# A change to a kernel

A Trainium2 kernel in raw Bass. Each change is traced through the code before it is run; then its result is given, and at the end why.

## The inputs

From the reference program:

~~~python
kernel_name = 'mk_conv_preact_d4_conv_nchw256_r4_baff97'
~~~

The reference program's inputs, by name, type and shape:

~~~text
x: float32 [32, 64, 28, 28]
L0_conv_fc1_w: float32 [16, 64]
L0_conv_fc2_w: float32 [256, 16]
L0_conv_fc2_b: float32 [256]
L0_conv_weight: float32 [4, 64, 64, 3, 3]
L1_conv_weight: float32 [64, 64, 3, 3]
L1_conv_w_scale: float32 [4]
L1_conv_ps_scale_p: float32 [4]
L1_conv_ps_scale_n: float32 [4]
L3_conv_w_proj: float32 [192, 64]
L3_conv_b_proj: float32 [192]
L3_conv_gn_w: float32 [64]
L3_conv_gn_b: float32 [64]
L3_conv_w_out: float32 [64, 64]
L3_conv_b_out: float32 [64]
~~~

## The kernel

This version passes the check below. Parts that the changes do not touch are left out, as marked.

~~~python
from contextlib import ExitStack
import numpy as np
import concourse.bass as bass
from concourse import mybir
B, C, H, W = 32, 64, 28, 28
T = H * W
NP = B // 2
HC = H // 2
CH = HC * W
BANK = 512
HID, KEXP = 16, 4
NG, GC = 4, 16
HP, WP = H + 2, W + 2
FLAT = HP * WP - 2
NH, DK = 4, 16
TT = 4 * W
NT = T // TT
# ... lines 18 to 24 left out
MAGIC = 1.5 * 2.0**23
SPS_RANGE = 2.0**14
QN, QP, QW = -128.0, 127.0, 3.0
F32, BF16, F16 = mybir.dt.float32, mybir.dt.bfloat16, mybir.dt.float16
# ... lines 29 to 31 left out
FIELDS = [
    ("fold", 64), ("l1_sw", NG), ("l1_sps", NG), ("l1_sign", 1), ("l1_sps_all", 2 * NG),
    ("ident", 128), ("dct", TT), ("fc1", 2 * HID), ("fc2", KEXP * 128), ("fc2_b", KEXP),
# ... lines 35 to 44 left out
W0_COLS = KEXP * C * 9
W1_ROWS = GC * 3 * 2
W1_COLS = NG * 3 * 128
ROWS_HM, ROWS_L, ROWS_ALL = DK * 6, DK * 7, DK * 7 + 2
def build(nc, x_in, params, w0_in, w1_in, out, q_dram, k_dram, neg_dram):
    ctx = ExitStack()
    with ctx:
        def sb(name, shape, dt=F32):
            return ctx.enter_context(nc.sbuf_tensor(name, shape, dt))
        def sem(name):
            return ctx.enter_context(nc.semaphore(name))
        x = sb("x", [128, NP, T])
        par = sb("par", [128, PARAMS])
        def P(name, rows=128):
            return par[0:rows, AT[name][0]:AT[name][1]]
        bn4 = sb("bn4", [128, 4, 2, 6])
        mv = sb("mv", [128, NP, 2])
# ... lines 62 to 64 left out
        magic = sb("magic", [128, 1])
        gmean = sb("gmean", [128, NP])
        grstd = sb("grstd", [128, NP])
# ... lines 68 to 73 left out
        scale3 = sb("scale3", [128, NP])
# ... lines 75 to 77 left out
        cut = [0]
        def part(shape, dt=F32):
            n = int(np.prod(shape[1:])) * mybir.dt.size(dt) // 4
            a = arena[0:shape[0], cut[0]:cut[0] + n]
            cut[0] += n
            assert cut[0] <= ARENA, cut[0]
            if dt is not F32:
                a = a.bitcast(dt)
            names = " ".join("abcde"[:len(shape) - 1])
            if len(shape) > 2:
                a = a.rearrange(f"p ({names}) -> p {names}", **dict(zip("abcde", shape[1:])))
            return a
        w0 = part([128, KEXP, 9 * C])
        agg = [part([128, 9, C]) for _ in range(2)]
        tap_w = [part([128, 9, C]) for _ in range(2)]
        PAD = HP * WP + 4
        pads = [part([128, PAD]) for _ in range(2)]
        pooled = part([128, NP])
        hid = part([2 * HID, NP])
        logit = part([128, NP, KEXP])
        lmax = part([128, NP])
        prob = part([128, NP, KEXP])
# ... lines 100 to 106 stand in the diff
        inv_sw = part([128, NG])
        ratio = part([128, NG])
        sps = part([128, NG])
        sps_rest = part([128, NG])
        sps_abs = part([128, 2 * NG])
# ... lines 112 to 114 left out
        sps_part = part([128, 2, NG], F16)
        sdiag = part([128, 2, NG, C], F16)
        capped = part([128, T], F16)
        quant = [part([128, NG, T], F16) for _ in range(4)]
# ... lines 119 to 127 stand in the diff
        xs = part([128, T])
        q32 = part([128, T])
        k32 = part([128, T])
        rest = part([128, T])
        q_parts = part([128, 3, T], BF16)
        k_parts = part([128, 3, T], BF16)
        assert cut[0] <= l2_from
        mx = [part([128, 2, NM]) for _ in range(2)]
        mx_all = part([128, NM])
        negm = part([NM, 2, 128], BF16)
        probs = [part([TT, NH, CH]) for _ in range(2)]
        heads = [part([128, T]) for _ in range(4)]
        den_packed = part([NH * DEN_ROWS, T // DEN_ROWS])
        den_row = part([NH, T])
        den = part([128, T])
        proj = part([128, T])
        gate = part([128, T])
# ... lines 145 to 156 left out
        s_w1 = sem("s_w1")
# ... lines 158 to 162 left out
        s_var = sem("s_var")
        s_root = sem("s_root")
        s_l0v = sem("s_l0v")
# ... lines 166 to 171 stand in the diff
        s_mixed = sem("s_mixed")
# ... lines 173 to 179 stand in the diff
        s_hi = sem("s_hi")
        s_split = sem("s_split")
        s_shift = [sem(f"s_shift{n}") for n in range(2)]
        s_psum1 = sem("s_psum1")
        s_round = sem("s_round")
        s_quant = sem("s_quant")
        s_sum = sem("s_sum")
        s_sumx = sem("s_sumx")
        s_xn2 = sem("s_xn2")
        s_t2 = [sem(f"s_t2_{k}") for k in range(4)]
        s_e2 = {k: sem(f"s_e2_{k}") for k in (0, 1, 2)}
# ... lines 191 to 210 left out
        s_affine = sem("s_affine")
# ... lines 212 to 244 left out
        def at_ring(s, what):
            return len(FIRST) + sum(len(list(ring(t))) for t in range(s)) + list(ring(s)).index(what)
# ... lines 247 to 249 left out
        U_ACC0 = 2 * (NT - 1) + 3
# ... lines 251 to 266 left out
        def stacked(n):
            return 16 * STACK_DMAS * n
        def n_pool(s):
# ... lines 270 to 283 stand in the diff
            for s in range(B):
                step(s)
        def stack(eng, done, to, im, of):
            for part in range(3):
                rows = slice(part * 3 * DK, min((part + 1) * 3 * DK, ROWS_L))
                if of == 0 and part < 2:
                    src = q_dram[:, part:part + 1, im].to_broadcast([DK, 3, NH * T])
# ... lines 291 to 302 left out
        def _(sp):
            sp.dma_start(par[:, 0:PARAMS_L1], params[:, 0:PARAMS_L1]).then_inc(s_par_l1, 16)
            out_dram = out.rearrange("(n i) c h w -> (i c) n (h w)", i=2)
            for q in range(4):
# ... lines 307 to 310 left out
                if q == 0:
                    sp.dma_start(par[:, PARAMS_L1:PARAMS], params[:, PARAMS_L1:PARAMS]).then_inc(s_par, 16)
                    sp.dma_start(w0[:, :, :].rearrange("p k n -> p (k n)"), w0_in).then_inc(s_w0, 16)
            sp.dma_start(w1_raw.rearrange("p g y n -> p (g y n)"), w1_in).then_inc(s_w1, 16)
# ... lines 315 to 327 stand in the diff
            def stack_step(im, s, of):
                stack(sp, s_stack[im], (qs, ks)[of][(s + 3) % 4], im, of)
            def minus_max(n, s):
                sp.wait_ge(s_mf, nth_t(s + 1) + 1)
# ... lines 332 to 337 left out
                sp.dma_start(rows[:, :, QT * 128:T],
# ... lines 339 to 361 left out
            def fan_out(s):
                sp.wait_ge(s_row, 16 * s)
                for h in range(NH):
                    sp.dma_start(den[2 * DK * h:2 * DK * h + DK, :],
                                 den_row[h:h + 1, :].unsqueeze(1).to_broadcast([1, DK, T])).then_inc(s_den, 16)
# ... lines 367 to 406 left out
        def _(pool):
            chain = [0]
            def link(ins):
# ... lines 410 to 429 stand in the diff
                    split1[p % 2][:, 1, :].rearrange("p (y x) -> p y x", y=HP)[:, 1:1 + H, 1:1 + W],
                    xn1[:, :].rearrange("p (y x) -> p y x", y=H),
                    split1[p % 2][:, 0, :].rearrange("p (y x) -> p y x", y=HP)[:, 1:1 + H, 1:1 + W],
                    ALU.subtract).then_inc(s_split, 1)
# ... lines 434 to 442 left out
            def split(n, k0, dma_done):
                for k, (full, to) in enumerate(((q32, q_parts), (k32, k_parts))):
# ... lines 445 to 450 left out
                    nc.gpsimd.tensor_tensor(rest[:, :], full[:, :], to[:, 0, :], ALU.subtract).then_inc(s_pool, 1)
# ... lines 452 to 454 left out
                    nc.gpsimd.tensor_tensor(to[:, 2, :], rest[:, :], to[:, 1, :], ALU.subtract).then_inc(s_pool, 1)
                    pool.wait_ge(s_pool, n(4 * k + 4))
            def add_xs(p):
                nc.gpsimd.tensor_tensor(xp(p), xp(p), xs[:, :], ALU.add).then_inc(s_pool, 1)
# ... lines 459 to 467 left out
            nc.gpsimd.memset(den[:, :], 1.0).then_inc(s_ones, 1)
            def divide(img, n):
                a = heads[img % 4][:, :]
# ... lines 471 to 477 stand in the diff
                if has_qk(s):
                    p = (s + 3) // 2
                    pool.wait_ge(s_xs, n_qk(s) + 1)
# ... lines 481 to 493 left out
            def out_step(n, k, p):
                pool.wait_ge(s_gate, k)
                nc.gpsimd.tensor_tensor(xp(p), xp(p), proj[:, :], ALU.add).then_inc(s_pool, 1)
                nc.gpsimd.tensor_tensor(gate[:, :], proj[:, :], gate[:, :], ALU.mult).then_inc(s_pool, 1)
                pool.wait_ge(s_pool, n(2))
                nc.gpsimd.tensor_tensor(xp(p), xp(p), gate[:, :], ALU.add).then_inc(s_done, 1)
            l3_steps(l3_pool)
        @block.scalar
        def _(act):
            def roots(name):
                act.wait_ge(s_var, nth_stats(name))
                a, b = STATS[name]
                nc.scalar.activation(root[:, a:b], tot[:, a:b], ACT.Sqrt).then_inc(s_root, 1)
            def pad(p):
# ... lines 508 to 510 left out
                nc.scalar.activation(
                    pads[p % 2][:, 0:HP * WP].rearrange("p (y x) -> p y x", y=HP)[:, 1:1 + H, 1:1 + W],
                    xp(p).rearrange("p (y x) -> p y x", y=H), ACT.Identity,
                    bias=col(shift0, p), scale=col(grstd, p)).then_inc(s_pad, 1)
            def exponentials(g):
                act.wait_ge(s_l0v, 4 * (g + 1))
                a, b = STATS["0" + GROUPS[g]]
# ... lines 518 to 525 stand in the diff
                    rows = slice(im * C, (im + 1) * C)
                    for k, (t0, t1) in enumerate(((0, 8), (8, 9))):
                        last = nc.scalar.activation(
                            tap_w[p % 2][rows, t0:t1, :].rearrange("p t n -> p (t n)"),
                            ps[rows, W_BANKS[im][k], 0:(t1 - t0) * C], ACT.Copy)
# ... lines 531 to 540 left out
                if p == 0:
                    roots("0b")
                if p == 4:
                    roots("0c")
# ... lines 545 to 551 stand in the diff
                if p >= 2:
                    for n in range(2):
                        act.wait_ge(s_shift[n], 32 * NG * (p - 1))
                nc.scalar.activation(
                    split1[p % 2][:, 0, :].rearrange("p (y x) -> p y x", y=HP)[:, 1:1 + H, 1:1 + W],
                    xn1[:, :].rearrange("p (y x) -> p y x", y=H), ACT.Copy).then_inc(s_hi, 1)
            roots("0a")
            act.wait_ge(s_init, 1)
            pad(0)
# ... lines 561 to 563 left out
                first_expert(p)
            for p in range(NP):
                l0(p)
# ... lines 567 to 572 stand in the diff
                    nc.scalar.activation(halves(rounded[u % 4]), two(2 * (u % 2)), ACT.Identity,
# ... lines 574 to 581 stand in the diff
                if p == 14:
                    roots("2a")
            quantise(NP - 1)
            def copy2(k, to, q):
                act.wait_ge(s_t2[k], q + 1)
                for b, (t0, t1) in enumerate(((0, 4), (4, NT))):
                    nc.scalar.activation(
                        to[q % 2][:, t0:t1, :].rearrange("p t n -> p (t n)"),
                        ps[0:TT, 2 * k + b, 0:(t1 - t0) * 128], ACT.Copy).then_inc(s_e2[k], 1)
            def rows2(q):
# ... lines 592 to 594 left out
                for b, (t0, t1) in enumerate(((0, 4), (4, NT))):
                    nc.scalar.activation(
                        row_dct[q % 2].rearrange("p (v y) -> p y v", y=H)[:, 4 * t0:4 * t1, :],
                        ps[:, 2 + b, 0:(t1 - t0) * TT].rearrange("p (y v) -> p y v", v=W),
                        ACT.Copy).then_inc(s_e2[1], 1)
            def l2(p):
# ... lines 601 to 606 left out
                if p in PRODUCTS:
# ... lines 608 to 610 left out
                    if PRODUCTS[p] == "q":
# ... lines 612 to 614 left out
                    elif PRODUCTS[p] == "k":
                        if n > 1:
                            act.wait_ge(s_pool, 9)
                        take_k(n, 0)
                    else:
                        act.wait_ge(s_ones, 1)
# ... lines 621 to 634 stand in the diff
                                     scale=DK**0.5).then_inc(s_taken, 1)
            def take_k(n, place):
                act.wait_ge(s_s, n + 1)
                nc.scalar.activation(halves(k32), two(2 * place), ACT.Identity, bias=P("bk"),
                                     scale=1.0).then_inc(s_taken, 1)
            def take_v(n, place, a, b):
                act.wait_ge(s_s, n + 1)
                for k, (t0, t1) in enumerate(((0, 4), (4, NT))):
                    src = ps[0:TT, 2 * place + k, 0:(t1 - t0) * 128].rearrange(
                        "p (t i h d) -> p i t h d", i=2, h=NH, d=DK)
                    for im, to in enumerate((a, b)):
                        last = nc.scalar.activation(to[:, t0:t1, :, 0:DK], src[:, im], ACT.Copy)
                last.then_inc(s_taken, 1)
            def take_out(n, place):
                act.wait_ge(s_s, n + 1)
                nc.scalar.activation(halves(proj), two(2 * place), ACT.Identity, bias=half_b_out[:, 0:1],
                                     scale=0.5).then_inc(s_taken, 1)
                act.wait_ge(s_taken, n + 1)
                nc.scalar.activation(gate[:, :], proj[:, :], ACT.Tanh).then_inc(s_gate, 1)
            def take_heads(img, c, pv):
                act.wait_ge(s_pv, pv)
                nc.scalar.activation(heads[img % 4][:, c * CH:(c + 1) * CH], ps[:, BANK_ACC, 0:CH],
                                     ACT.Copy).then_inc(s_acc, 1)
            for p in range(NP + 2):
                l2(p)
            def l3(s):
                for what in ring(s):
                    n = at_ring(s, what)
                    place = at_ring(s, what) % 2
                    if what == "q":
                        act.wait_ge(s_pool, n_pool(s))
                        take_q(n, place)
                    elif what == "k":
                        take_k(n, place)
                    elif what == "v":
                        take_v(n, place, vs[(s + 2) % 4], vs[(s + 3) % 4])
                    elif what == "out":
# ... lines 672 to 674 left out
                    else:
                        w, pair = divmod(what, 2)
                        act.wait_ge(s_s, n + 1)
                        if s >= 1 or w >= 2:
                            act.wait_ge(s_pv, NW * s + w - 1)
                        nc.scalar.activation(probs[w % 2][:, 2 * pair:2 * pair + 2, :],
# ... lines 681 to 690 stand in the diff
            take_heads(B - 1, 1, NW * B)
            act.wait_ge(s_done, NP - 1)
            n = at_ring(B - 1, NU - 1) + 1
            take_out(n, n % 2)
        @block.tensor
        def _(pe):
            def fc1(g):
                pe.wait_ge(s_l0v, 4 * g + 1)
                a, b = STATS["0" + GROUPS[g]]
                nc.tensor.matmul(ps[0:2 * HID, 7, 128:128 + b - a], P("fc1"), pooled[:, a:b],
                                 start=True, stop=True).then_inc(s_l0t, 1)
            def fc2(g):
                pe.wait_ge(s_l0v, 4 * g + 2)
                a, b = STATS["0" + GROUPS[g]]
                for k in range(KEXP):
                    at = 256 + k * (b - a)
                    last = nc.tensor.matmul(ps[:, 7, at:at + b - a], P("fc2", 2 * HID)[:, k * 128:(k + 1) * 128],
# ... lines 708 to 710 left out
            for im in range(2):
                last = nc.tensor.matmul(ps[im * C:(im + 1) * C, 6, 0:1], P("w_out"), P("bv"), start=True, stop=True)
            last.then_inc(s_bias, 1)
# ... lines 714 to 720 stand in the diff
                    pe.wait_ge(s_l0v, 3)
                if p - 1 in FC1_PAIR:
                    pe.wait_ge(s_l0v, 4 * FC1_PAIR[p - 1] + 2)
                if p - 1 in FC2_PAIR:
                    pe.wait_ge(s_l0v, 4 * FC2_PAIR[p - 1] + 3)
                for tap in range(9):
                    for im in range(2):
                        rows = slice(im * C, (im + 1) * C)
                        n = tap % 8 * C
                        last = nc.tensor.matmul(ps[rows, W_BANKS[im][tap // 8], n:n + C], agg[p % 2][rows, tap, :],
                                                P("ident")[rows, im * C:(im + 1) * C], start=True, stop=True)
                last.then_inc(s_aggt, 1)
            def l0(p):
# ... lines 734 to 743 left out
                for tap in range(9):
                    y, dx = divmod(tap, 3)
                    for im in range(2):
                        rows = slice(im * C, (im + 1) * C)
                        for c in range(2):
                            at = (y + c * HC) * WP + dx
                            rhs = pads[p % 2][rows, at:at + HC * WP].rearrange("p (y x) -> p y x", x=WP)[:, :, 0:W]
# ... lines 751 to 758 left out
            for p in range(NP):
                l0(p)
            pe.wait_ge(s_w1q, 1)
            def l1_conv(p, u):
                im, g = divmod(u, NG)
                if g == 0:
                    pe.wait_ge(s_shift[im], 32 * NG * (p + 1))
                if 8 * p + u >= 2:
                    pe.wait_ge(s_round, 8 * p + u - 1)
                elif u == 1:
                    pe.wait_ge(s_added, 3 * (NP - 1))
# ... lines 770 to 776 stand in the diff
                last.then_inc(s_psum1, 1)
            def l1_sum(p, first, end):
                bank = 4 + 2 * (p % 2)
# ... lines 780 to 785 left out
                for k in range(first, end):
                    c, n = divmod(k, 2 * NG)
                    g, half = divmod(n, 2)
                    for im in range(2):
                        last = nc.tensor.matmul(
                            ps[im * C:(im + 1) * C, bank + c, 0:CH], sdiag[:, half, g, :],
                            quant[2 * (p % 2) + im][:, g, c * CH:(c + 1) * CH],
                            start=(n == 0), stop=(n == 2 * NG - 1), tile_position=(0, im * C))
                if end == SUM_STEPS:
                    last.then_inc(s_sum, 1)
            SUM_STEPS = 4 * NG
            SUM_AT = {3: (0, 3), 4: (3, 6), 5: (6, 9), 6: (9, 12), 7: (12, SUM_STEPS)}
            def l1(p):
                for u in range(2 * NG):
# ... lines 800 to 804 left out
            def step2(k, q):
                b = q % 2
                if k == 0:
# ... lines 808 to 810 left out
                    else:
                        pe.wait_ge(s_e2[0], 2 * q)
                        pe.wait_ge(s_taken, n_product(q))
                elif k == 1:
                    pe.wait_ge(s_e2[0], 2 * q + 2)
                    if q >= 1:
                        pe.wait_ge(s_e2[1], 2 * q)
                elif k == 2:
                    pe.wait_ge(s_e2[1], 2 * q + 2)
                    if q == 0:
                        pe.wait_ge(s_sumx, NP)
                    else:
                        pe.wait_ge(s_e2[2], 2 * q)
                else:
                    pe.wait_ge(s_e2[2], 2 * q + 2)
                    if q >= 1:
                        pe.wait_ge(s_v2, 2 * q)
                for t in range(NT):
                    bank, n = 2 * k + t // 4, t % 4
                    if k % 2 == 0:
                        src = (xn2 if k == 0 else row_dct)[b][:, t * TT:(t + 1) * TT]
                        last = nc.tensor.transpose(ps[0:TT, bank, n * 128:(n + 1) * 128], src, P("ident"))
                    else:
                        src = (x_t if k == 1 else row_t)[b][:, t, :]
                        last = nc.tensor.matmul(ps[:, bank, n * TT:(n + 1) * TT], src, P("dct", TT),
                                                start=True, stop=True)
                last.then_inc(s_t2[k], 1)
            def l2(p):
                for k in range(4):
                    if k == 3 and p in PRODUCTS:
                        product(p)
                    if 0 <= p - k < NP:
# ... lines 843 to 849 stand in the diff
                    v_product(0)
                else:
                    qk_product("w" + PRODUCTS[p], 0)
# ... lines 853 to 862 left out
            def max_chunk(m, c):
# ... lines 864 to 870 left out
                else:
                    for h in range(NH):
                        last = nc.tensor.matmul(ps[32 * h:32 * (h + 1), bank, 0:CH], q[0:ROWS_L, h, T - 32:T],
# ... lines 874 to 879 left out
            def max_t(img):
                bank = free_bank(nth_t(img))
                pe.wait_ge(s_mx, img + 1)
                nc.tensor.transpose(ps[0:NM, bank, 0:128], mx_all[:, :], P("ident")).then_inc(s_m, 1)
            def qk_product(name, place, halfway=lambda: None):
                for c in range(2):
                    if c == 1:
                        halfway()
                    last = columns(ps[:, 2 * place + c, 0:CH], 128, P(name), xs[:, c * CH:(c + 1) * CH])
                last.then_inc(s_s, 1)
            def v_product(place, halfway=lambda: None):
                for t in range(NT):
                    if t == NT // 2:
                        halfway()
                    last = columns(ps[:, 2 * place + t // 4, (t % 4) * 128:(t % 4 + 1) * 128], TT,
                                   xs[:, t * TT:(t + 1) * TT], P("wv"))
                last.then_inc(s_s, 1)
            def out_product(place, img, halfway=lambda: None):
                for c in range(2):
                    if c == 1:
                        halfway()
                    for im in range(2):
                        for at in range(0, C, 32):
                            last = nc.tensor.matmul(ps[im * C + at:im * C + at + 32, 2 * place + c, 0:CH],
                                                    P("w_out")[:, at:at + 32],
# ... lines 905 to 907 left out
            def scores(s, u, place):
                w, pair = divmod(u, 2)
                c, jt = divmod(w, NT)
# ... lines 911 to 929 left out
            pe.wait_ge(s_e2[2], 2 * NP)
# ... lines 931 to 939 left out
            pe.wait_ge(s_e2[1], 2 * NP)
            def l3(s):
                def weigh_now(u):
# ... lines 943 to 945 left out
                    elif w is not None and w >= 0:
                        if w == 0 and s >= 1 or w == NT:
                            pe.wait_ge(s_acc, 2 * s + w // NT)
# ... lines 949 to 994 left out
        def _(dve):
            v = nc.vector
            chain = [0]
            def link(ins):
                chain[0] += 1
                ins.then_inc(s_dve, 1)
                dve.wait_ge(s_dve, chain[0])
            def stats(p):
# ... lines 1003 to 1005 left out
                link(v.bn_aggr(mv[:, p, :], bn4[:, p % 4, :, :].rearrange("p a b -> p (a b)")))
            def flat(a, span):
                return a[:, span[0]:span[1], :].rearrange("p a b -> p (a b)")
            def group_front(name, source, gm):
                span = STATS[name]
                n = slice(*span)
                link(v.stream_shuffle(flat(swapped, span), flat(source, span), [k ^ 1 for k in range(32)]))
                v.tensor_tensor(flat(both, span), flat(source, span), flat(swapped, span), ALU.add)
                link(v.tensor_tensor(dev[:, n], source[:, n, 0], swapped[:, n, 0], ALU.subtract))
                v.tensor_scalar(gm[:, n], both[:, n, 0], 0.5, None, ALU.mult)
                link(v.scalar_tensor_tensor(tmp[:, n], dev[:, n], 0.25, dev[:, n], ALU.mult, ALU.mult))
                link(v.scalar_tensor_tensor(tot[:, n], both[:, n, 1], 0.5, tmp[:, n], ALU.mult, ALU.add))
                v.tensor_scalar(tot[:, n], tot[:, n], EPS, None, ALU.add).then_inc(s_var, 1)
            def group_back(name, gr):
                n = slice(*STATS[name])
                dve.wait_ge(s_root, nth_stats(name))
                link(v.reciprocal(tmp[:, n], root[:, n]))
                link(v.tensor_tensor(tmp[:, n], tmp[:, n], tot[:, n], ALU.mult))
                link(v.tensor_tensor(tmp[:, n], tmp[:, n], root[:, n], ALU.add))
                link(v.tensor_scalar(tmp[:, n], tmp[:, n], 0.5, None, ALU.mult))
                link(v.reciprocal(gr[:, n], tmp[:, n]))
            def normalise(to, p, like=None):
                src = xp(p) if like is None else like(xp(p))
                return v.tensor_scalar(to, src, col(gmean, p), col(grstd, p), ALU.subtract, ALU.mult)
            for b in pads:
                last = v.memset(b[:, :], 0.0)
# ... lines 1032 to 1038 stand in the diff
            link(v.tensor_tensor(sps_abs[:, :], sps_abs[:, :], P("l1_sps_all"), ALU.max))
            link(v.tensor_reduce(sps_top[:, :], sps_abs[:, :], AX.X, ALU.max))
            v.tensor_scalar(sps_back[:, :], sps_top[:, :], 1.0 / SPS_RANGE, None, ALU.mult)
            link(v.reciprocal(sps_unit[:, :], sps_top[:, :]))
            link(v.tensor_scalar(sps[:, :], sps[:, :], sps_unit[:, 0:1], SPS_RANGE, ALU.mult, ALU.mult))
            for k in range(2):
                link(v.tensor_copy(sps_part[:, k, :], sps[:, :]))
                link(v.tensor_tensor(sps[:, :], sps[:, :], sps_part[:, k, :], ALU.subtract))
                link(v.tensor_copy(sps_rest[:, :], sps_part[:, k, :]))
                for g in range(NG):
                    last = v.tensor_scalar(sdiag[:, k, g, :], P("fold"), sps_rest[:, g:g + 1], None, ALU.mult)
# ... lines 1050 to 1053 left out
            def pool_inputs(g):
                n = slice(*STATS["0" + GROUPS[g]])
                v.scalar_tensor_tensor(pooled[:, n], dev[:, n], 0.5, grstd[:, n], ALU.mult, ALU.mult
                                       ).then_inc(s_l0v, 1)
                link(v.tensor_tensor(shift0[:, n], gmean[:, n], grstd[:, n], ALU.mult))
                v.tensor_scalar(shift0[:, n], shift0[:, n], -1.0, None, ALU.mult).then_inc(s_mixed, 1)
# ... lines 1060 to 1064 left out
            def logits(g):
# ... lines 1066 to 1068 left out
                for k in range(KEXP):
                    at = 256 + k * size
                    last = v.tensor_scalar(logit[:, n, k], ps[:, 7, at:at + size], P("fc2_b")[:, k:k + 1],
                                           1.0 / HID**0.5, ALU.add, ALU.mult)
# ... lines 1073 to 1075 left out
                v.tensor_tensor(logit[:, n, :], logit[:, n, :],
                                lmax[:, n].unsqueeze(2).to_broadcast([128, size, KEXP]), ALU.subtract
                                ).then_inc(s_l0v, 1)
            def shares(g):
                n = slice(*STATS["0" + GROUPS[g]])
                dve.wait_ge(s_l0s, g + 1)
                link(v.tensor_reduce(lmax[:, n], prob[:, n, :], AX.X, ALU.add))
                link(v.reciprocal(lmax[:, n], lmax[:, n]))
                v.tensor_tensor(prob[:, n, :], prob[:, n, :],
                                lmax[:, n].unsqueeze(2).to_broadcast([128, n.stop - n.start, KEXP]), ALU.mult
# ... lines 1086 to 1088 left out
            group_front("0a", mv, gmean)
            dve.wait_ge(s_par, 16)
            v.tensor_scalar(q_bias[:, :], P("bq"), DK**0.5, None, ALU.mult)
            dve.wait_ge(s_bias, 1)
            v.tensor_scalar(half_b_out[:, :], ps[:, 6, 0:1], P("b_out"), 0.5, ALU.add, ALU.mult).then_inc(s_init, 1)
            group_back("0a", grstd)
# ... lines 1095 to 1098 left out
            def mix(p):
                a = agg[p % 2].rearrange("p t i -> p (t i)")
                dve.wait_ge(s_first, p + 1)
                for k in range(1, KEXP):
                    last = v.scalar_tensor_tensor(a, w0[:, k, :], prob[:, p, k:k + 1], a, ALU.mult, ALU.add)
                    if k < KEXP - 1:
                        link(last)
                last.then_inc(s_agg, 1)
# ... lines 1107 to 1112 stand in the diff
            def l0(p):
# ... lines 1114 to 1121 stand in the diff
                if p == 4:
                    group_front("0c", mv, gmean)
                    group_back("0c", grstd)
                    pool_inputs(2)
                if p == 12:
                    group_front("1a", mv, gmean)
                if p == 13:
                    group_back("1a", grstd)
                    norm1(0)
                if p == 14:
                    norm1(1)
# ... lines 1133 to 1139 left out
                v.tensor_tensor(xc[:, 0, :], xc[:, 0, :], ps[:, bank, 0:CH], ALU.add).then_inc(s_added, 1)
                for im in range(2):
                    rows, to = slice(im * C, (im + 1) * C), (im + 1) % 2 * C
                    v.tensor_tensor(xc[rows, 1, :], xc[rows, 1, :], ps[to:to + C, bank + 1, 0:CH],
                                    ALU.add).then_inc(s_added, 1)
# ... lines 1145 to 1148 left out
            def norm1(q):
                if q >= 1:
                    dve.wait_ge(s_split, q)
                normalise(xn1[:, :], q).then_inc(s_xn1, 1)
            for p in range(NP):
                l0(p)
            group_front("1b", mv, gmean)
            def clip_sums(p):
# ... lines 1157 to 1162 stand in the diff
                                    ALU.max).then_inc(s_quant, 1)
                    dve.wait_ge(s_quant, 8 * p + u + 1)
            def add_sums(p):
                dve.wait_ge(s_sum, p + 1)
                v.scalar_tensor_tensor(halves(xp(p)), two(4 + 2 * (p % 2)), sps_back[:, 0:1], halves(xp(p)),
                                       ALU.mult, ALU.add).then_inc(s_sumx, 1)
                dve.wait_ge(s_sumx, p + 1)
                stats(p)
            for p in range(1, NP):
# ... lines 1172 to 1179 stand in the diff
                    group_front("2a", mv, gmean)
                if p == 14:
                    group_back("2a", grstd)
# ... lines 1183 to 1191 left out
            group_front("2b", mv, gmean)
            def add2(q):
                dve.wait_ge(s_t2[3], q + 1)
                for b, (t0, t1) in enumerate(((0, 4), (4, NT))):
                    xc = xp(q).rearrange("p (k v) -> p v k", v=W)[:, 4 * t0:4 * t1, :]
                    v.tensor_tensor(xc, xc, ps[:, 6 + b, 0:(t1 - t0) * TT].rearrange("p (v k) -> p v k", k=H),
                                    ALU.add).then_inc(s_v2, 1)
                dve.wait_ge(s_v2, 2 * (q + 1))
                stats(q)
            def second_front(name, again):
                span = STATS[name]
                n = slice(*span)
                v.scalar_tensor_tensor(mv_scaled[:, n, 0], dev[:, n], 0.5, grstd[:, n], ALU.mult, ALU.mult)
                link(v.tensor_tensor(mv_scaled[:, n, 1], grstd[:, n], grstd[:, n], ALU.mult))
                link(v.tensor_tensor(mv_scaled[:, n, 1], mv_scaled[:, n, 1], mv[:, n, 1], ALU.mult))
                group_front(again, mv_scaled, shift3)
            def affine(name):
                n = slice(*STATS[name])
                link(v.tensor_scalar(scale3[:, n], scale3[:, n], P("gn_w"), None, ALU.mult))
                link(v.tensor_tensor(shift3[:, n], shift3[:, n], scale3[:, n], ALU.mult))
                link(v.tensor_scalar(shift3[:, n], shift3[:, n], -1.0, P("gn_b"), ALU.mult, ALU.add))
                link(v.tensor_tensor(scale3[:, n], scale3[:, n], grstd[:, n], ALU.mult))
                link(v.tensor_tensor(tmp[:, n], gmean[:, n], scale3[:, n], ALU.mult))
                v.tensor_tensor(shift3[:, n], shift3[:, n], tmp[:, n], ALU.subtract).then_inc(s_affine, 1)
            def tokens(p):
                v.tensor_scalar(xs[:, :], xp(p), col(scale3, p), col(shift3, p), ALU.mult, ALU.add).then_inc(s_xs, 1)
# ... lines 1218 to 1235 stand in the diff
                if 1 <= p < NP - 1:
                    norm2(p + 1)
                if p >= 3:
# ... lines 1239 to 1251 left out
            def split_max(img):
# ... lines 1253 to 1257 left out
                link(v.tensor_scalar(negm[:, 0, :], turned, -1.0, None, ALU.mult))
                v.scalar_tensor_tensor(negm[:, 1, :], turned, -1.0, negm[:, 0, :], ALU.mult, ALU.subtract
                                       ).then_inc(s_mf, 1)
            def reciprocals(n16):
                dve.wait_ge(s_packed, n16)
                v.reciprocal(den_packed[:, :], den_packed[:, :]).then_inc(s_recip, 1)
# ... lines 1264 to 1269 left out
            def l3(s):
                for u in range(NU):
                    if has_max(s, u):
                        take_max(max_units(s, u))
                    if u == U_LAST and s + 1 < B:
# ... lines 1275 to 1288 stand in the diff
            for c in range(2):
                dve.wait_ge(s_acc, 2 * B - 1 + c)
                part_of = slice(c * CH, (c + 1) * CH)
                a, sums = heads[(B - 1) % 4][:, part_of], xs[:, part_of]
                link(v.stream_shuffle(sums, a, [DK + d % DK for d in range(2 * DK)]))
                link(v.reciprocal(sums, sums))
                last = v.tensor_tensor(a, a, sums, ALU.mult)
            last.then_inc(s_head, 1)
            dve.wait_ge(s_gate, NP)
            link(v.scalar_tensor_tensor(gate[:, :], gate[:, :], 1.0, proj[:, :], ALU.add, ALU.mult))
            v.tensor_tensor(xp(NP - 1), xp(NP - 1), gate[:, :], ALU.add).then_inc(s_done, 1)
def pack(a):
# ... lines 1301 to 1311 left out
    n = W
# ... lines 1313 to 1315 left out
    put("dct", np.kron(np.eye(4, dtype=f), d.T), slice(0, TT))
    put("fc1", diag2(a["L0_conv_fc1_w"].T))
    fc2 = a["L0_conv_fc2_w"].reshape(KEXP, C, HID)
    put("fc2", np.concatenate([diag2(fc2[k].T) for k in range(KEXP)], 1), slice(0, 2 * HID))
    put("fc2_b", np.tile(a["L0_conv_fc2_b"].reshape(KEXP, C).T, (2, 1)))
    put("l1_sw", np.broadcast_to(a["L1_conv_w_scale"], (128, NG)))
# ... lines 1322 to 1329 left out
    for k, name in enumerate(("wq", "wk", "wv")):
        m = diag2(w[:, k].reshape(C, C).T)
# ... lines 1332 to 1340 left out
    wo[:, :DK] = a["L3_conv_w_out"].T.reshape(NH, DK, C)
    put("w_out", wo.reshape(128, C))
    put("b_out", np.tile(a["L3_conv_b_out"], 2)[:, None])
    w0 = a["L0_conv_weight"].transpose(1, 0, 3, 4, 2).reshape(C, W0_COLS)
    w0 = np.ascontiguousarray(np.tile(w0, (2, 1)))
    w1 = a["L1_conv_weight"].reshape(C, NG, GC, 3, 3).transpose(2, 4, 1, 3, 0)
    w1 = np.broadcast_to(w1[None, :, :, :, :, None, :], (2, GC, 3, NG, 3, 2, C))
    return par, w0, np.ascontiguousarray(w1).reshape(W1_ROWS, W1_COLS)
def kernel(**inputs):
# ... lines 1350 to 1352 left out
    par, w0, w1 = pack(a)
    arrays = {"x_in": a["x"], "par_in": par, "w0_in": w0, "w1_in": w1}
# ... lines 1355 to 1363 left out
~~~

## The check

Each version is built for the chip and then run in the instruction-level simulator with its race detector on. The run must end, and the outputs must be finite and agree with the reference within bounds. A version can fail by a data race, a semaphore race, a deadlock, NaN or inf, wrong values, a read of memory that it has not written, or a refusal by the build. The simulator fills memory that was never written with NaN and refuses most reads of bytes that still belong to an earlier tile.

## Change 1, to the kernel above

~~~diff
--- before.py
+++ after.py
@@ -100,7 +100,7 @@
         shift0 = part([128, NP])
         w1_raw = part([W1_ROWS, NG, 3, 128])
         split1 = [part([128, 2, HP * WP], F16) for _ in range(2)]
-        shifted = [part([W1_ROWS, NG, HP * WP], F16) for _ in range(2)]
+        shifted = [[part([W1_ROWS, NG, HP * WP], F16) for _ in range(2)] for _ in range(2)]
         xn1 = part([128, T])
         rounded = [part([128, T]) for _ in range(4)]
         w1 = part([W1_ROWS, NG, 3, 128], F16)
@@ -119,9 +119,9 @@
         xn2 = [part([128, T]) for _ in range(2)]
         x_t = [part([TT, NT, 128]) for _ in range(2)]
         row_dct = [part([128, T]) for _ in range(2)]
+        l2_from = cut[0] - 2 * (2 * T + NT * 128)
+        cut[0] = 0
         row_t = [part([TT, NT, 128]) for _ in range(2)]
-        l2_from = cut[0] - 2 * 2 * (T + NT * 128)
-        cut[0] = 0
         qs = [part([128, NH, T], BF16) for _ in range(4)]
         ks = [part([128, NH, T], BF16) for _ in range(4)]
         vs = [part([TT, NT, NH, 2 * DK]) for _ in range(4)]
@@ -166,6 +166,7 @@
         s_l0t = sem("s_l0t")
         s_l0s = sem("s_l0s")
         s_agg = sem("s_agg")
+        s_agg_pool = sem("s_agg_pool")
         s_aggt = sem("s_aggt")
         s_convw = sem("s_convw")
         s_first = sem("s_first")
@@ -173,7 +174,7 @@
         s_pad = sem("s_pad")
         s_conv = sem("s_conv")
         s_added = sem("s_added")
-        s_scales = sem("s_scales")
+        s_zeros = sem("s_zeros")
         s_prep = sem("s_prep")
         s_w1q = sem("s_w1q")
         s_xn1 = sem("s_xn1")
@@ -270,14 +271,17 @@
             return 9 * n_qk(s) + 2 * n_out(s)
         W_BANKS = (0, 1), (2, 7)
         STATS = {"0a": (0, 4), "0b": (4, 8), "0c": (8, 16), "1a": (0, 12), "1b": (12, 16), "2a": (0, 12), "2b": (12, 16),
-                 "3a": (0, 4), "4a": (0, 4), "3b": (4, 12), "4b": (4, 12), "3c": (12, 16), "4c": (12, 16)}
+                 "3a": (0, 8), "4a": (0, 8), "3b": (8, 16), "4b": (8, 16)}
         def nth_stats(name):
             return list(STATS).index(name) + 1
+        POOL_MIXES = range(2, 8)
+        def share(k):
+            return rounded[k - 1][:, 0:9 * C]
         GROUPS = "abc"
         def group_of(p):
             return 0 if p < 4 else 1 if p < 8 else 2
         FC1_PAIR, FC2_PAIR = {1: 1, 5: 2}, {2: 1, 6: 2}
-        PRODUCTS = {10: "q", 11: "k", 12: "v", 14: "q", 15: "k"}
+        PRODUCTS = {13: "q", 14: "k", 15: "v", 16: "q", 17: "k"}
         def n_product(p):
             return sum(t < p for t in PRODUCTS)
         def l3_steps(step):
@@ -315,13 +319,13 @@
             def shift_step(p):
                 sp.wait_ge(s_split, p + 1)
                 for im in range(2):
-                    if p >= 1:
-                        sp.wait_ge(s_psum1, 8 * (p - 1) + 4 * im + 4)
+                    if p >= 2:
+                        sp.wait_ge(s_psum1, 8 * (p - 2) + 4 * im + 4)
                     for g in range(NG):
                         for k in range(2):
                             src = split1[p % 2][im * C + g * GC:im * C + (g + 1) * GC, k, :]
                             over = bass.AP(src.tensor, src.offset, [list(src.ap)[0], [1, 3], [1, FLAT]])
-                            sp.dma_start(shifted[im][k * 3 * GC:(k + 1) * 3 * GC, g, 0:FLAT],
+                            sp.dma_start(shifted[p % 2][im][k * 3 * GC:(k + 1) * 3 * GC, g, 0:FLAT],
                                          over).then_inc(s_shift[im], 16)
             for p in range(NP):
                 shift_step(p)
@@ -410,20 +414,19 @@
                 chain[0] += 1
                 ins.then_inc(s_prep, 1)
                 pool.wait_ge(s_prep, chain[0])
-            pool.wait_ge(s_w1, 16)
-            pool.wait_ge(s_scales, 1)
             for a in split1:
-                last = nc.gpsimd.memset(a[:, :, :], 0.0)
-            link(last)
-            for g in range(NG):
-                for sign, n0 in ((1.0, 0), (-1.0, 64)):
-                    a = w1_raw[:, g, :, n0:n0 + 64]
-                    last = nc.gpsimd.tensor_scalar(a, a, sign, 0.0, ALU.mult, ALU.max)
-                link(last)
-                a = w1_raw[:, g, :, :]
-                link(nc.gpsimd.tensor_scalar(a, a, inv_sw[0:W1_ROWS, g:g + 1], QW, ALU.mult, ALU.min))
-                link(nc.gpsimd.tensor_scalar(w1[:, g, :, :], a, MAGIC, MAGIC, ALU.add, ALU.subtract))
-            nc.gpsimd.memset(magic[:, :], MAGIC).then_inc(s_w1q, 1)
+                nc.gpsimd.memset(a[:, :, :], 0.0)
+            nc.gpsimd.memset(magic[:, :], MAGIC).then_inc(s_zeros, 1)
+            def mix(p):
+                a = agg[p % 2].rearrange("p t i -> p (t i)")
+                pool.wait_ge(s_first, p + 1)
+                for k in range(1, KEXP):
+                    last = nc.gpsimd.tensor_tensor(a, a, share(k), ALU.add)
+                    if k < KEXP - 1:
+                        link(last)
+                last.then_inc(s_agg_pool, 1)
+            for p in POOL_MIXES:
+                mix(p)
             def low(p):
                 pool.wait_ge(s_hi, p + 1)
                 nc.gpsimd.tensor_tensor(
@@ -471,7 +474,7 @@
                 pool.wait_ge(s_den, n)
                 nc.gpsimd.tensor_tensor(a, a, den[:, :], ALU.mult).then_inc(s_head, 1)
             def tokens(p):
-                pool.wait_ge(s_affine, 2 if p < 12 else 3)
+                pool.wait_ge(s_affine, 1 if p < 8 else 2)
                 nc.gpsimd.tensor_scalar(xs[:, :], xp(p), col(scale3, p), col(shift3, p), ALU.mult, ALU.add
                                         ).then_inc(s_xs, 1)
             def l3_pool(s):
@@ -518,8 +521,14 @@
                 nc.scalar.activation(prob[:, a:b, :], logit[:, a:b, :], ACT.Exp).then_inc(s_l0s, 1)
             def first_expert(p):
                 act.wait_ge(s_mixed, 2 * group_of(p) + 2)
-                nc.scalar.activation(agg[p % 2].rearrange("p t i -> p (t i)"), w0[:, 0, :], ACT.Copy,
-                                     scale=prob[:, p, 0:1]).then_inc(s_first, 1)
+                last = nc.scalar.activation(agg[p % 2].rearrange("p t i -> p (t i)"), w0[:, 0, :], ACT.Copy,
+                                            scale=prob[:, p, 0:1])
+                if p in POOL_MIXES:
+                    if p > POOL_MIXES[0]:
+                        act.wait_ge(s_agg_pool, p - POOL_MIXES[0])
+                    for k in range(1, KEXP):
+                        last = nc.scalar.activation(share(k), w0[:, k, :], ACT.Copy, scale=prob[:, p, k:k + 1])
+                last.then_inc(s_first, 1)
             def l0(p):
                 act.wait_ge(s_aggt, p + 1)
                 for im in range(2):
@@ -545,7 +554,7 @@
                 if p == 12:
                     roots("1a")
                 if p == 14:
-                    act.wait_ge(s_w1q, 1)
+                    act.wait_ge(s_zeros, 1)
                     high(0)
             def high(p):
                 act.wait_ge(s_xn1, p + 1)
@@ -567,6 +576,10 @@
             high(1)
             def quantise(p):
                 for u in range(2 * NG):
+                    if (p, u) == (0, 3):
+                        high(2)
+                    if u == (7 if p == 0 else 5) and p + 3 < NP:
+                        high(p + 3)
                     act.wait_ge(s_psum1, 8 * p + u + 1)
                     if 8 * p + u >= 4:
                         act.wait_ge(s_quant, 8 * p + u - 3)
@@ -574,8 +587,6 @@
                                          bias=magic[:, 0:1], scale=ratio[:, u % NG:u % NG + 1]
                                          ).then_inc(s_round, 1)
             for p in range(1, NP):
-                if p >= 2:
-                    high(p)
                 quantise(p - 1)
                 if p == 1:
                     roots("1b")
@@ -621,14 +632,10 @@
                         take_v(n, 0, vs[0], vs[1])
                 if p == 1:
                     roots("2b")
-                if p == 7:
+                if p == 11:
                     roots("3a")
-                if p == 8:
+                if p == 12:
                     roots("4a")
-                if p == 15:
-                    roots("3b")
-                if p == 16:
-                    roots("4b")
             def take_q(n, place):
                 act.wait_ge(s_s, n + 1)
                 nc.scalar.activation(halves(q32), two(2 * place), ACT.Identity, bias=q_bias[:, 0:1],
@@ -681,10 +688,10 @@
                                              two(2 * place, rows=slice(0, TT)), ACT.Exp).then_inc(s_taken, 1)
                         if what == 1 and s >= 1:
                             take_heads(s - 1, 1, NW * s)
-                        if what == 12 and s == 1:
-                            roots("3c")
-                        if what == 12 and s == 2:
-                            roots("4c")
+                        if what == 18 and s == 2:
+                            roots("3b")
+                        if what == 18 and s == 4:
+                            roots("4b")
                         if what == U_ACC0:
                             take_heads(s, 0, NW * s + NT)
             l3_steps(l3)
@@ -714,7 +721,10 @@
             fc1(0)
             fc2(0)
             def l0_transpose(p):
-                pe.wait_ge(s_agg, p + 1)
+                if p in POOL_MIXES:
+                    pe.wait_ge(s_agg_pool, p + 1 - POOL_MIXES[0])
+                else:
+                    pe.wait_ge(s_agg, p + 1 - (len(POOL_MIXES) if p > POOL_MIXES[0] else 0))
                 if p >= 1:
                     pe.wait_ge(s_convw, p)
                 if p == 0:
@@ -770,7 +780,7 @@
                 for c in range(2):
                     for y in range(3):
                         top = (y + c * HC) * WP
-                        rhs = shifted[im][:, g, top:top + HC * WP].rearrange("p (y x) -> p y x", x=WP)[:, :, 0:W]
+                        rhs = shifted[p % 2][im][:, g, top:top + HC * WP].rearrange("p (y x) -> p y x", x=WP)[:, :, 0:W]
                         for at in (0, C):
                             last = nc.tensor.matmul(ps[at:at + C, 2 * (u % 2) + c, 0:CH], w1[:, g, y, at:at + C],
                                                     rhs, start=(y == 0), stop=(y == 2), tile_position=(0, at))
@@ -843,7 +853,7 @@
                         step2(k, p - k)
             def product(p):
                 n = n_product(p)
-                pe.wait_ge(s_e2[0], 2 * (p + 1))
+                pe.wait_ge(s_e2[0], 2 * min(p + 1, NP))
                 pe.wait_ge(s_taken, n)
                 pe.wait_ge(s_xs, 1 if n < 3 else 2)
                 if PRODUCTS[p] == "v":
@@ -1032,7 +1042,7 @@
             last.then_inc(s_init, 1)
             dve.wait_ge(s_par_l1, 16)
             link(v.reciprocal(ratio[:, :], P("l1_sps")))
-            v.reciprocal(inv_sw[:, :], P("l1_sw")).then_inc(s_scales, 1)
+            v.reciprocal(inv_sw[:, :], P("l1_sw"))
             link(v.tensor_tensor(ratio[:, :], ratio[:, :], P("l1_sw"), ALU.mult))
             link(v.tensor_scalar(sps[:, :], P("l1_sps"), P("l1_sign"), None, ALU.mult))
             link(v.tensor_scalar(sps_abs[:, :], P("l1_sps_all"), -1.0, None, ALU.mult))
@@ -1107,6 +1117,19 @@
             dve.wait_ge(s_mixed, 2)
             mix(0)
             mix(1)
+            def weights1(g):
+                dve.wait_ge(s_w1, 16)
+                for sign, n0 in ((1.0, 0), (-1.0, 64)):
+                    a = w1_raw[:, g, :, n0:n0 + 64]
+                    last = v.tensor_scalar(a, a, sign, 0.0, ALU.mult, ALU.max)
+                link(last)
+                a = w1_raw[:, g, :, :]
+                link(v.tensor_scalar(a, a, inv_sw[0:W1_ROWS, g:g + 1], QW, ALU.mult, ALU.min))
+                last = v.tensor_scalar(w1[:, g, :, :], a, MAGIC, MAGIC, ALU.add, ALU.subtract)
+                if g < NG - 1:
+                    link(last)
+                else:
+                    last.then_inc(s_w1q, 1)
             for p in range(4, 8):
                 early_stats(p)
             group_front("0b", mv, gmean)
@@ -1114,8 +1137,10 @@
                 if p == 0:
                     group_back("0b", grstd)
                     pool_inputs(1)
-                if p + 2 < NP:
+                if p + 2 < NP and p + 2 not in POOL_MIXES:
                     mix(p + 2)
+                if 8 <= p <= 11:
+                    weights1(p - 8)
                 if 1 <= p <= 4:
                     early_stats(6 + 2 * p)
                     early_stats(7 + 2 * p)
@@ -1157,6 +1182,10 @@
                 if p >= 2:
                     dve.wait_ge(s_sum, p - 1)
                 for u in range(2 * NG):
+                    if (p, u) == (0, 1):
+                        norm1(2)
+                    if u == (5 if p == 0 else 3) and p + 3 < NP:
+                        norm1(p + 3)
                     dve.wait_ge(s_round, 8 * p + u + 1)
                     link(v.tensor_scalar(capped[:, :], rounded[u % 4][:, :], MAGIC, QP, ALU.subtract, ALU.min))
                     v.tensor_scalar(quant[2 * (p % 2) + u // NG][:, u % NG, :], capped[:, :], QN, None,
@@ -1172,8 +1201,6 @@
                 if p == 2:
                     group_back("1b", grstd)
                 clip_sums(p - 1)
-                if p + 1 < NP:
-                    norm1(p + 1)
                 if p >= 2:
                     add_sums(p - 2)
                 if p == 13:
@@ -1218,18 +1245,17 @@
             for p in range(NP + 3):
                 if p == 2:
                     group_back("2b", grstd)
-                if p in (7, 15):
-                    group_front({7: "3a", 15: "3b"}[p], mv, gmean)
-                if p in (8, 16):
-                    group_back({8: "3a", 16: "3b"}[p], grstd)
-                    second_front(*{8: ("3a", "4a"), 16: ("3b", "4b")}[p])
-                if p in (9, 17):
-                    group_back({9: "4a", 17: "4b"}[p], scale3)
-                    affine({9: "4a", 17: "4b"}[p])
-                if p == 9:
+                if p == 11:
+                    group_front("3a", mv, gmean)
+                if p == 12:
+                    group_back("3a", grstd)
+                    second_front("3a", "4a")
+                if p == 13:
+                    group_back("4a", scale3)
+                    affine("4a")
                     dve.wait_ge(s_affine, 1)
                     tokens(0)
-                if p == 13:
+                if p == 16:
                     dve.wait_ge(s_pool, 1)
                     dve.wait_ge(s_s, 3)
                     tokens(1)
@@ -1275,14 +1301,14 @@
                         join_max(s + 1)
                     if u == U_MT and s + 1 < B:
                         split_max(s + 1)
-                    if u == 10 and s == 1:
-                        group_front("3c", mv, gmean)
-                    if u == 10 and s == 2:
-                        group_back("3c", grstd)
-                        second_front("3c", "4c")
-                    if u == 10 and s == 3:
-                        group_back("4c", scale3)
-                        affine("4c")
+                    if u == 14 and s == 2:
+                        group_front("3b", mv, gmean)
+                    if u == 14 and s == 4:
+                        group_back("3b", grstd)
+                        second_front("3b", "4b")
+                    if u == 14 and s == 6:
+                        group_back("4b", scale3)
+                        affine("4b")
                     if u == U_RECIP and s >= 1:
                         reciprocals(16 * s)
             l3_steps(l3)
~~~

### Trace

1. Hunks in order.
- `shifted` becomes `[p % 2][im]`, four fp16 buffers. `l2_from` and `cut[0] = 0` move ahead of `row_t`.
- `s_agg_pool` is new; `s_scales` goes and `s_zeros` comes.
- STATS 3/4 are regrouped (0,8),(8,16). `POOL_MIXES` = 2..7, `share(k)` sits in `rounded`, and PRODUCTS sits at 13..17.
- `shift_step` waits on image p-2 instead of p-1.
- Pool loses the w1 quantiser and gains `mix`. Its `tokens` waits `s_affine` 1 or 2.
- ACT: `first_expert` writes shares; `high` moves into `quantise`; roots move.
- PE: the `s_agg` split, the `shifted` index, and `min(p + 1, NP)`.
- DVE: `weights1`, mix skipping, `norm1` placement, and 3/4 group timing.

2. Space, in 4-byte words. `w0` 2304, `agg` 1152, `tap_w` 1152, `pads` 1808 and the small L0 tiles through `shift0` 192 reach 6608. `w1_raw` 1536, `split1` 1800, `shifted` 4*1800 = 7200, `xn1` 784, `rounded` 3136 and `w1` 768 reach 21832. The scales, `sdiag`, `capped` and `quant` end near 28783. `xn2` + `x_t` + `row_dct` = 1568+1792+1568 = 4928 = `2 * (2 * T + NT * 128)`, so `l2_from` is the start of `xn2`. The L3 side is 1792 (`row_t`) + 6272 + 6272 + 3584 + 3136 + 2352 = 23408, below 28783, so the assert holds. ARENA's value is left out; the L2 end is 33711, against 31903 before. Together with `x` (12544) it stays under the roughly 53248 usable words.

3. Does `row_t` at 0..1792 hit live data? It lies over `w0`, last read by the L0 mixes. PE passes all of L0 and L1 before the L2 results that ACT copies there. The tail buffers `den`, `proj` and `gate` shift onto `x_t`/`row_dct`, which die no later than the former `row_dct`/`row_t`. The waits of the left-out Pool lines cannot be checked.

4. Pool mix. For p=2, ACT writes `agg[0]` and shares 1..3, then increments `s_first` to 3. Pool waits 3, makes three adds with `link` between them, and sets `s_agg_pool` 1. PE waits p+1-2 = 1. For p=3, ACT waits `s_agg_pool` 1 before overwriting the shares. For p=7 PE waits 6. For p=8 PE waits `s_agg` 9-6 = 3, and DVE has mixed 0, 1, 8. `share` needs 576 of 784 columns. Quantise(0) overwrites `rounded` only after ACT passed `s_aggt` 8, which follows Pool's last add. Counts agree.

5. w1 preparation on DVE: `dve.wait_ge(s_w1, 16)`, linked steps, and at g=3 `last.then_inc(s_w1q, 1)`; PE waits `s_w1q` 1. `inv_sw` is written many linked DVE instructions earlier. `magic` and the `split1` zeros are covered by ACT's `act.wait_ge(s_zeros, 1)` before `high(0)`; `low(0)` follows through `s_hi`. All operands are in SBUF, so their memory space is legal.

6. Can the moved `high`/`norm1` deadlock? At (0,1) DVE's `norm1(2)` waits `s_split` 2, supplied after `high(1)`, which precedes `quantise(0)`. At (0,3) ACT's `high(2)` waits `s_xn1` 3. At (0,5) `norm1(3)` waits `s_split` 3, after ACT's (0,3). At (0,7) `high(3)` follows. For p=1, `high(4)` at u=5 waits `s_shift` 384, from shift_step(2), whose `s_psum1` thresholds are 4 and 8. The last is p=12, `high(15)`. No cycle.

7. Shift buffers as data. Image 2 reuses `shifted[0][im]` after `s_psum1` 4 (im 0) or 8 (im 1), when PE has finished image 0 there. The overwrite itself is safe if PE's reads started from complete data.

8. Is the count on `s_shift` still unambiguous? Each image adds 8 DMAs * 16 = 128 per `im`; PE waits `pe.wait_ge(s_shift[im], 32 * NG * (p + 1))`, which is 128 for image 0. Formerly shift_step(1) waited `s_psum1` 4 (im 0), so PE had consumed image 0 and all its DMAs were complete before any image 1 DMA was issued. That wait now exists only from `p >= 2`, against p-2.

9. What else could order shift_step(1) after the DMAs of shift_step(0)? SP only waits `s_split` 2. That needs Pool `low(1)`, which waits `s_hi` 2. ACT's `high(1)` waits `s_xn1` 2, and its `s_shift` wait is under `if p >= 2`. `norm1(1)` waits `s_split` 1, which is increased by Pool's subtraction, not by the DMAs. None waits for image 0's DMA completion. So the 8 DMAs of image 0 and the 8 of image 1 can be in flight together on `s_shift[0]`.

10. The DMAs share the SP queue; does that order their increments? The Trainium skill's DMA page says completion is not FIFO per issuing engine, and that two in-flight DMAs sharing one semaphore can meet a wait before the earlier has landed. So 112 from image 0 plus 16 from image 1 meets 128, and PE's image 0 convolution may read an unfinished `shifted[0][0]`. The two `s_shift` semaphores separate `im`, not p parity.

11. A middle trip, image 6: shift_step(7) waits `s_psum1` 8*5+4 = 44, proving image 5 consumed. `high(7)` waits `s_shift` 128*6 = 768, images 0..5. Image 6's DMAs may still fly while image 7's are issued, and PE waits 896 for image 6. The same hole exists up to image 15. ACT's `high` waits count on the same ambiguous totals.

12. L2 products. At 13, PE waits `s_e2[0]` 28 and `s_xs` 1 from DVE's `tokens(0)` at p=13. 3a's front at 11 has `add2(7)` done at 10. `tokens(1)` at 16 waits `s_s` 3, from PE's v product at 15. p=16 and 17 use 32 on `s_e2[0]`, and ACT's loop reaches 17. This holds.

13. L3 statistics. The nth values are 3b = 10 and 4b = 11. DVE fronts at s=2 and s=4 (u=14) precede ACT's roots at item 18; the backs come at s=4 and s=6. Pool first needs `s_affine` 2 for pair 8, at s=12. `dev[:, 8:16]` survives. No fault in the printed lines.

14. The fault in steps 8 to 11 is structural on every image boundary: the removed wait was the only one separating generations on `s_shift`. The forecast is that the race detector reports PE's (or ACT's) `s_shift` wait as reachable by different increments, ahead of any wrong value. The dependent read of `shifted` could instead be named as a data race, which ranks second.

Verdict before the run: it fails with a semaphore race (chance of passing: 14 in 100).

### Result

The version failed with a semaphore race.

~~~text
SemaphoreRace: SP (I-82) increments semaphore 132:s_shift0 from 128 to 144 and is not ordered after PE (I-6732)'s wait for it >= 128, which can be met by SP (I-65) (incremented it to 16), SP (I-66) (incremented it to 32), SP (I-67) (incremented it to 48), SP (I-68) (incremented it to 64), SP (I-69) (incremented it to 80), SP (I-70) (incremented it to 96), SP (I-71) (incremented it to 112), SP (I-72) (incremented it to 128) and also by SP (I-66) (incremented it to 32), SP (I-67) (incremented it to 48), SP (I-68) (incremented it to 64), SP (I-69) (incremented it to 80), SP (I-70) (incremented it to 96), SP (I-71) (incremented it to 112), SP (I-72) (incremented it to 128) and this update: on hardware the wait may pass after either.
~~~

## Trying a fix

Steps 8 to 10 found it: SP (I-82) is image 1's first DMA on `s_shift0`, able to replace one of SP (I-65) to (I-72) in PE (I-6732)'s count of 128. A repair must order each image's increments behind the previous image's; a wait in `shift_step` serves PE's and ACT's waits alike.

~~~diff
--- before.py
+++ after.py
@@ -322,4 +322,6 @@
                     if p >= 2:
                         sp.wait_ge(s_psum1, 8 * (p - 2) + 4 * im + 4)
+                    if p >= 1:
+                        sp.wait_ge(s_shift[im], 32 * NG * p)
                     for g in range(NG):
                         for k in range(2):
~~~

Before image p, SP waits for all 128 * p counts of that `im`, so every later increment follows those that any earlier `s_shift` wait counted. No buffer, count or semaphore is added, and the awaited DMAs are already issued, so no cycle arises. Both pairs of `shifted` buffers stay in use. The remaining risk is a hidden second fault, likeliest where the shifted L3 tail buffers meet left-out Pool waits. Chance of passing: 77 in 100.

The patched version passed the check.

The run confirms that SP's wait on each half's own count removes the semaphore race; the version was not run on a chip. The patch cures the fault for PE's and ACT's waits alike. It gives up one overlap: DMAs of neighbouring images on one `im` can no longer be in flight together, though their `shifted` buffers differ. The run fits the forecast's no cycle; no hidden second fault showed. The try's "must" is too strict: by the rule below, it would also do to order an image's increments after the waits for the earlier counts, or to give each parity of p its own semaphore, whose reuse the p-2 wait orders.

## Why change 1 failed

For a wait for at least a count, an increment that it did not count is safe when it is ordered after the wait, or after the increments that the wait counted. Before the change the first held for PE: `8 * (p - 1) + 4 * im + 4` on `s_psum1` showed that PE had waited for and used the same half of image p-1.

The patch supplies the second, by SP's own wait on `s_shift[im]`.

A chip could be harmed (not run): the Trainium skill's DMA page says two in-flight DMAs sharing a semaphore can satisfy a wait before the earlier has landed, so PE could convolve an unfinished `shifted[0][0]`.

The trace in hindsight. The forecast of a semaphore race was right. Steps 9 and 10 decided it: nothing printed waits between the DMAs of images 0 and 1, and "112 from image 0 plus 16 from image 1" meets PE's wait.

Step 14 holds for neighbouring images: `high(p)` asks only for the count of images up to p-2, and image p-1's increments could help to meet it.

Step 8 is false in "all its DMAs were complete before any image 1 DMA was issued": `s_psum1` 4 proves only the im 0 half of image 0, and its im 1 DMAs could still be in flight when image 1's im 0 DMAs were issued. Each half has its own semaphore, so the old counts were still safe.

Step 11 is false in "proving image 5 consumed": 44 covers im 0 only; im 1 needs 48.

The patched version leaves the mixes, `weights1`, products and L3 statistics as they are, and its pass agrees with steps 4, 5, 12 and 13 in the simulator, though no run tested those hunks alone. Steps 2 and 3 leaned on the left-out ARENA value and Pool lines; the pass settles that the arena fits the build. The data race ranked second would be a consequence of the same fault.

To carry over. When a buffer is doubled and the producer's wait is relaxed by one generation, check every wait on the DMA completion semaphore: each increment that it does not count must be ordered after that wait or after the increments that it counts, since neighbouring generations in flight can otherwise fill one another's counts. A producer's wait for the previous generation's full count gives this order; so does a semaphore per slot, if the slot's reuse is ordered after the wait.
